# A change to a kernel

A Trainium2 kernel in Tile for eight cores. Each change is traced through the code before it is run; then its result is given, and at the end why.

## The inputs

From the reference program:

~~~python
kernel_name = 'mk_xattn_ffn_d1_seqx_r4_a95ef8'
~~~

The reference program's inputs, by name, type and shape, before any split over the cores:

~~~text
x: bfloat16 [8, 256, 512]
ctx_512: bfloat16 [8, 256, 128]
L0_ffn_gate_w: bfloat16 [512, 8]
L0_ffn_w_gate: bfloat16 [8, 512, 352]
L0_ffn_w_up: bfloat16 [8, 512, 352]
L0_ffn_w_down: bfloat16 [8, 352, 512]
L0_ffn_sw_gate: bfloat16 [512, 704]
L0_ffn_sw_up: bfloat16 [512, 704]
L0_ffn_sw_down: bfloat16 [704, 512]
~~~

## The kernel

This version passes the check below.

~~~python
import concourse.bass as bass
import concourse.tile as tile
from concourse import mybir
from concourse.masks import make_identity
from concourse.libnrt import PhysicalAddress
from concourse.replica_groups import get_dma_mask_from_physical, logical_to_physical_core_id
ACT = mybir.ActivationFunctionType
ALU = mybir.AluOpType
BF = mybir.dt.bfloat16
F32 = mybir.dt.float32
I32 = mybir.dt.int32
MESH = ("core_a", "core_b", "hbm")
def input_shard_spec():
    return {"x": (MESH, None, None), "ctx_512": (MESH, None, None)}
def route_to(arm, rank):
    first = arm.logical - arm.logical % 8
    phys = logical_to_physical_core_id(first + rank, arm.node_id_4)
    pa = PhysicalAddress.from_phys(phys)
    return pa.pnc, arm.pa.rid, get_dma_mask_from_physical(arm.pa.phys, phys)
def kernel(tc, ins, outs):
    nc = tc.nc
    x, ctx, out = ins["x"], ins["ctx_512"], outs[0]
    with (
        tc.sbuf_pool(name="wts", bufs=1) as wp,
        tc.sbuf_pool(name="const", bufs=1) as cp,
        tc.sbuf_pool(name="work", bufs=2) as sp,
        tc.sbuf_pool(name="hid", bufs=3) as hp,
        tc.psum_pool(name="ps_sc", bufs=2) as ps_sc,
        tc.psum_pool(name="ps_1", bufs=1) as ps_1,
        tc.psum_pool(name="ps_m", bufs=1) as ps_m,
    ):
        x_sb = cp.tile([128, 2, 512], BF, name="x_sb")
        nc.sync.dma_start(x_sb[:, 0, :], x[0, 0:128, :])
        ctx_sb = cp.tile([128, 2, 128], BF, name="ctx_sb")
        nc.scalar.dma_start(ctx_sb[:], ctx[0].rearrange("(p n) c -> p n c", n=2))
        nc.sync.dma_start(x_sb[:, 1, :], x[0, 128:256, :])
        gw = wp.tile([128, 4, 8], BF, name="gw")
        nc.sync.dma_start(gw[:], ins["L0_ffn_gate_w"].rearrange("(k p) e -> p k e", p=128))
        wg_s = wp.tile([128, 4, 704], BF, name="wg_s")
        wu_s = wp.tile([128, 4, 704], BF, name="wu_s")
        wd_s = wp.tile([128, 6, 512], BF, name="wd_s")
        nc.sync.dma_start(wg_s[:], ins["L0_ffn_sw_gate"].rearrange("(k p) h -> p k h", p=128))
        nc.sync.dma_start(wu_s[:], ins["L0_ffn_sw_up"].rearrange("(k p) h -> p k h", p=128))
        nc.sync.dma_start(wd_s[:, 0:5, :], ins["L0_ffn_sw_down"][0:640, :].rearrange("(t p) d -> p t d", p=128))
        nc.sync.dma_start(wd_s[0:64, 5, :], ins["L0_ffn_sw_down"][640:704, :])
        wdn = ins["L0_ffn_w_down"].rearrange("e h d -> (e h) d")
        wg_r = wp.tile([128, 4, 2816], BF, name="wg_r")
        wu_r = wp.tile([128, 4, 2816], BF, name="wu_r")
        wd_r = wp.tile([128, 22, 512], BF, name="wd_r")
        for e in range(8):
            nc.sync.dma_start(wg_r[:, :, e * 352 : (e + 1) * 352], ins["L0_ffn_w_gate"][e].rearrange("(k p) h -> p k h", p=128))
            nc.sync.dma_start(wu_r[:, :, e * 352 : (e + 1) * 352], ins["L0_ffn_w_up"][e].rearrange("(k p) h -> p k h", p=128))
            a, b = (352 * e) // 128, (352 * (e + 1)) // 128
            nc.sync.dma_start(wd_r[:, a:b, :], wdn[a * 128 : b * 128, :].rearrange("(t p) d -> p t d", p=128))
        E_T = mybir.EngineType
        with tc.manual_schedule(engines={E_T.PE, E_T.Activation, E_T.DVE, E_T.Pool}):
            _body(tc, nc, out, x_sb, ctx_sb, gw, wg_s, wu_s, wd_s, wg_r, wu_r, wd_r, cp, sp, hp, ps_sc, ps_1, ps_m)
K2_MAX = 192.0
def _body(tc, nc, out, x_sb, ctx_sb, gw, wg_s, wu_s, wd_s, wg_r, wu_r, wd_r, cp, sp, hp, ps_sc, ps_1, ps_m):
    E_T = mybir.EngineType
    jm = cp.tile([128, 128], I32, name="jm")
    nc.gpsimd.iota(jm[:], pattern=[[1, 128]], base=0, channel_multiplier=-1)
    pidx = cp.tile([128, 1], I32, name="pidx")
    nc.gpsimd.iota(pidx[:], pattern=[[0, 1]], base=0, channel_multiplier=1)
    jidx = cp.tile([128, 8], I32, name="jidx")
    nc.gpsimd.iota(jidx[:], pattern=[[1, 8]], base=0, channel_multiplier=0)
    vaug = cp.tile([128, 2, 8, 32], BF, name="vaug")
    nc.gpsimd.memset(vaug[:], 1.0)
    mhalf = cp.tile([128, 1], F32, name="mhalf")
    nc.vector.memset(mhalf[:], -0.5)
    junk = cp.tile([128, 512], BF, name="junk")
    nc.vector.memset(junk[:], 0.0)
    ones = cp.tile([128, 1], BF, name="ones")
    nc.vector.memset(ones[:], 1.0)
    ident = cp.tile([128, 128], BF, name="ident")
    nc.vector.tensor_scalar(ident[:], jm[:], 0, None, ALU.is_equal)
    hidx = cp.tile([128, 1], I32, name="hidx")
    nc.vector.tensor_scalar(hidx[:], pidx[:], 4, None, ALU.logical_shift_right)
    msk = cp.tile([128, 8], F32, name="msk")
    nc.vector.tensor_tensor(msk[:], hidx[:].broadcast_to([128, 8]), jidx[:], ALU.is_equal)
    def warm(n, pool=ps_m, tag="m"):
        w = pool.tile([128, 512], F32, name="warm", tag=tag)
        for _ in range(n):
            nc.tensor.matmul(w[:], lhsT=ident[:], rhs=junk[:], start=True, stop=True)
    sq = cp.tile([128, 16, 16], F32, name="sq")
    nc.scalar.activation(sq[:].rearrange("p h d -> p (h d)"), ctx_sb[:].rearrange("p n c -> p (n c)"), ACT.Square)
    warm(5)
    kT_ps = ps_1.tile([128, 2, 128], BF, name="kT_ps", tag="sch")
    for tt in range(2):
        nc.tensor.transpose(kT_ps[:, tt, :], ctx_sb[:, tt, :], ident[:])
    kT = cp.tile([128, 8, 256], BF, name="kT")
    def keys(js, on_dve=False):
        for j in js:
            if on_dve:
                nc.vector.tensor_scalar(kT[:, j, :], kT_ps[:].rearrange("p a b -> p (a b)"), msk[:, j : j + 1], None, ALU.mult)
                continue
            nc.scalar.activation(kT[:, j, :], kT_ps[:].rearrange("p a b -> p (a b)"), ACT.Copy, scale=msk[:, j : j + 1])
    keys((0, 2))
    qs, qT = {}, {}
    n_st = {}
    def rstd_of(mv):
        rs = sp.tile([128, 1], F32, name="rs")
        ve = sp.tile([128, 1], F32, name="ve")
        nc.vector.tensor_scalar(ve[:], mv[:, 1:2], 1e-5, None, ALU.add)
        nc.gpsimd.tensor_tensor(rs[:], ve[:], mhalf[:], ALU.pow)
        return rs
    def stats(st):
        st6 = sp.tile([128, 6], F32, name="st6")
        nc.vector.bn_stats(st6[:], x_sb[:, st, :])
        mv = sp.tile([128, 2], F32, name="mv")
        nc.vector.bn_aggr(mv[:], st6[:])
        n_st[st] = (mv, rstd_of(mv))
    def queries(st):
        mv, rs = n_st[st]
        q = cp.tile([128, 2, 4, 8, 16], BF, name=f"q{st}")
        nc.vector.tensor_scalar(
            q[:, 0].rearrange("p g j d -> p j g d"), x_sb[:, st, :].rearrange("p (j g d) -> p j g d", j=8, g=4), mv[:, 0:1], rs[:], ALU.subtract, ALU.mult
        )
        nc.vector.tensor_copy(q[:, 1].rearrange("p g j d -> p (g j d)"), q[:, 0].rearrange("p g j d -> p (g j d)"))
        qs[st] = q
    qps = {}
    def queries_t(st, p):
        if st == 0:
            qps[st, p] = ps_1.tile([128, 4, 128], BF, name="qT_ps", tag="y")
        elif p == 0:
            two = ps_1.tile([128, 2, 512], BF, name="qT2_ps", tag="y")
            for i in range(2):
                qps[st, i] = two[:, i, :].rearrange("p (g s) -> p g s", g=4)
        transposes(qps[st, p], qs[st], p)
    def transposes(dst, q, p):
        for g in range(4):
            nc.tensor.transpose(dst[:, g, :], q[:, p, g].rearrange("p j d -> p (j d)"), ident[:])
    def queries_e(st, p, on_act=False):
        if p == 0:
            qT[st] = cp.tile([128, 2, 512], BF, name=f"qT{st}")
        src = qps[st, p][:, :, :].rearrange("p g s -> p (g s)")
        if on_act == "half":
            nc.vector.tensor_copy(qT[st][:, p, 0:256], src[:, 0:256])
            nc.scalar.activation(qT[st][:, p, 256:512], src[:, 256:512], ACT.Copy)
        elif on_act:
            nc.scalar.activation(qT[st][:, p, :], src, ACT.Copy)
        else:
            nc.vector.tensor_copy(qT[st][:, p, :], src)
    flag1 = cp.tile([1, 1], I32, name="flag1")
    regs = []
    def check_keys():
        k2 = sp.tile([128, 16], F32, name="k2")
        nc.vector.reduce_sum(k2[:], sq[:], axis=mybir.AxisListType.X)
        ok = sp.tile([128, 16], BF, name="ok")
        ok1 = sp.tile([128, 1], BF, name="ok1")
        nc.vector.tensor_scalar(ok[:], k2[:], K2_MAX, None, ALU.is_le, op1=ALU.add, accum_out=ok1[:])
        cnt = ps_m.tile([1, 1], F32, name="cnt", tag="m")
        nc.tensor.matmul(cnt[:], lhsT=ok1[:], rhs=ones[:], start=True, stop=True)
        nc.scalar.activation(flag1[:], cnt[:], ACT.Copy)
    def load_flag():
        regs.append(nc.values_load(flag1[0:1, 0:1], engines=[E_T.PE, E_T.DVE], skip_runtime_bounds_check_because="only compared with a constant"))
    def shift_scores(st):
        with tc.If(regs[0] < 2048, preferred_fallthrough_block=False):
            q = qs[st]
            raw = sp.tile([128, 512], BF, name="raw")
            nc.vector.tensor_copy(raw[:], qps[st, 0][:, :, :].rearrange("p g s -> p (g s)"))
            km = sp.tile([128, 256], BF, name="km")
            on = sp.tile([128, 1], F32, name="on")
            oi = sp.tile([128, 1], I32, name="oi")
            neg = sp.tile([128, 4, 8], F32, name="neg")
            nc.vector.tensor_scalar(oi[:], pidx[:], -2, None, ALU.bitwise_and)
            for j in range(8):
                nc.vector.tensor_scalar(km[:], kT[:, j, :], msk[:, j : j + 1], None, ALU.mult)
                nc.vector.tensor_scalar(on[:], oi[:], 16 * (j ^ 1), None, ALU.is_equal)
                nc.vector.tensor_scalar(kT[:, j, :], km[:], on[:], None, ALU.add)
                sc = ps_sc.tile([128, 4, 256], F32, name="sc_t", tag="sc")
                for g in range(4):
                    nc.tensor.matmul(sc[:, g, :], lhsT=raw[:, g * 128 : g * 128 + 128], rhs=km[:], start=True, stop=True)
                nc.vector.reduce_max(neg[:, :, j], sc[:], axis=mybir.AxisListType.X, negate=True)
            hi = sp.tile([128, 4, 8], BF, name="hi")
            nc.vector.tensor_copy(hi[:], neg[:])
            for p in range(2):
                for i in range(4):
                    j = 2 * i + p
                    nc.vector.tensor_copy(q[:, p, :, j ^ 1, 0], hi[:, :, j])
                    nc.vector.tensor_tensor(q[:, p, :, j ^ 1, 1], neg[:, :, j], hi[:, :, j], ALU.subtract)
            transposes(qps[st, 0], q, 0)
    Es, x1s, s6s, xTs, cbs, mvs = {}, {}, {}, {}, {}, {}
    CH = [(rr, p, tt) for rr in range(2) for p in range(2) for tt in range(2)]
    def att_init(st):
        Es[st] = cp.tile([128, 2, 8, 4, 128], BF, name=f"E{st}")
        x1s[st] = cp.tile([128, 512], F32, name=f"x1_{st}")
        s6s[st] = cp.tile([128, 4, 6], F32, name=f"st6b{st}")
    def chunk(st, c, alone=False):
        chunk_exp(st, c, chunk_mm(st, c, alone))
    def chunk_exp(st, c, sc):
        rr, p, tt = CH[c]
        Ev = Es[st][:].rearrange("p n (r q) g s -> p n r q (g s)", q=2)
        nc.scalar.activation(Ev[:, tt, rr * 2 : rr * 2 + 2, p, :], sc[:], ACT.Exp, scale=0.25)
    def chunk_mm(st, c, alone):
        rr, p, tt = CH[c]
        if alone:
            sc = ps_1.tile([128, 2, 512], F32, name="sch", tag="sch")
        else:
            sc = ps_sc.tile([128, 2, 512], F32, name="sc", tag="sc")
        for r2 in range(2):
            j = 4 * rr + 2 * r2 + p
            if c == 0 or st == 1 and c >= 5:
                r = slice(32 * (j // 2), 32 * (j // 2) + 32)
                nc.tensor.matmul(sc[:, r2, :], lhsT=kT[r, j, tt * 128 : tt * 128 + 128], rhs=qT[st][r, p, :], start=True, stop=True, tile_position=(r.start, 0))
            else:
                nc.tensor.matmul(sc[:, r2, :], lhsT=kT[:, j, tt * 128 : tt * 128 + 128], rhs=qT[st][:, p, :], start=True, stop=True)
        return sc
    pvs = {}
    def pv_mm(st, rr, ps, pool=ps_m, tag="m"):
        pv = pool.tile([128, len(ps), 8, 17], F32, name="pv", tag=tag)
        pvs[st, rr, ps] = pv
        for i, p in enumerate(ps):
            for r2 in range(2):
                j = 4 * rr + 2 * r2 + p
                for g in range(4):
                    for tt in range(2):
                        nc.tensor.matmul(pv[:, i, r2 * 4 + g, :], lhsT=Es[st][:, tt, j, g, :], rhs=vaug[:, tt, j, 0:17], start=tt == 0, stop=tt == 1)
    def pv_t(rr):
        o = ps_m.tile([128, 512], F32, name="oT_ps", tag="m")
        for tt in range(2):
            for c in range(4):
                j = 4 * rr + c
                nc.tensor.matmul(
                    o[32 * c : 32 * c + 32, :], lhsT=vaug[:, tt, j, :], rhs=Es[1][:, tt, j].rearrange("t g s -> t (g s)"),
                    start=tt == 0, stop=tt == 1, tile_position=(0, 32 * c),
                )
        oT = sp.tile([128, 512], BF, name="oT")
        nc.scalar.activation(oT[:], o[:], ACT.Copy)
        return oT
    def pv_back(rr, oT):
        pv = ps_m.tile([128, 4, 4, 32], BF, name="pvb", tag="m")
        for g in range(4):
            nc.tensor.transpose(pv[:, g].rearrange("s c d -> s (c d)"), oT[:, g * 128 : g * 128 + 128], ident[:])
        rec = sp.tile([128, 4, 4, 1], F32, name="rec_b")
        nc.vector.reciprocal(rec[:], pv[:, :, :, 16:17])
        at = sp.tile([128, 4, 4, 16], F32, name="at_b")
        nc.vector.tensor_tensor(at[:], pv[:, :, :, 0:16], rec[:].broadcast_to([128, 4, 4, 16]), ALU.mult)
        h = slice(rr * 256, rr * 256 + 256)
        v4 = lambda t: t[:, h].rearrange("s (c g d) -> s g c d", c=4, g=4)
        nc.vector.tensor_tensor(v4(x1s[1][:]), at[:], v4(x_sb[:, 1, :]), ALU.add)
        for i in range(2):
            nc.vector.bn_stats(s6s[1][:, rr * 2 + i, :], x1s[1][:, rr * 256 + i * 128 : rr * 256 + i * 128 + 128])
    def att_out(st, *pieces):
        recs, ats = [], []
        half = lambda t, rr, ps: t.rearrange("s (r q c) -> s q r c", r=4, q=2)[:, ps[0] : ps[-1] + 1, 2 * rr : 2 * rr + 2, :]
        for rr, ps in pieces:
            rec = sp.tile([128, len(ps), 8, 1], F32, name=f"rec{len(ps)}")
            nc.vector.reciprocal(rec[:], pvs[st, rr, ps][:, :, :, 16:17])
            recs.append(rec)
        for (rr, ps), rec in zip(pieces, recs):
            n = len(ps)
            at = sp.tile([128, n, 8, 16], F32, name=f"at{n}")
            nc.vector.tensor_tensor(at[:], pvs[st, rr, ps][:, :, :, 0:16], rec[:].broadcast_to([128, n, 8, 16]), ALU.mult)
            ats.append(at)
        for (rr, ps), at in zip(pieces, ats):
            nc.vector.tensor_tensor(half(x1s[st][:], rr, ps), at[:].rearrange("s q (r g) d -> s q r (g d)", r=2), half(x_sb[:, st, :], rr, ps), ALU.add)
        for rr, ps in pieces:
            for p in ps:
                nc.vector.bn_stats(s6s[st][:, rr * 2 + p, :], half(x1s[st][:], rr, (p,))[:, 0])
    def ln2(st):
        mv = sp.tile([128, 2], F32, name="mvb")
        nc.vector.bn_aggr(mv[:], s6s[st][:])
        mvs[st] = (mv, rstd_of(mv))
    xns = {}
    def xnorm(st):
        mv, rs = mvs[st]
        xns[st] = sp.tile([128, 512], BF, name="xn")
        for rr in range(2):
            h = slice(rr * 256, rr * 256 + 256)
            nc.vector.tensor_scalar(xns[st][:, h], x1s[st][:, h], mv[:, 0:1], rs[:], ALU.subtract, ALU.mult)
    def xt(st, banks):
        xT = cp.tile([128, 4, 128], BF, name=f"xT{st}")
        n = 4 // len(banks)
        for i, (pool, tag) in enumerate(banks):
            xT_ps = pool.tile([128, n, 128], BF, name="xT_ps", tag=tag)
            for k in range(n):
                nc.tensor.transpose(xT_ps[:, k, :], xns[st][:, (i * n + k) * 128 : (i * n + k + 1) * 128], ident[:])
            nc.vector.tensor_copy(xT[:, i * n : i * n + n, :], xT_ps[:])
        xTs[st] = xT
    combs = {}
    def route(st, pool, tag):
        xT = xTs[st]
        lg = pool.tile([128, 8], F32, name="lg", tag=tag)
        for k in range(4):
            nc.tensor.matmul(lg[:], lhsT=xT[:, k, :], rhs=gw[:, k, :], start=k == 0, stop=k == 3)
        lgs = sp.tile([128, 8], F32, name="lgs")
        nc.vector.tensor_copy(lgs[:], lg[:])
        top = sp.tile([128, 8], F32, name="top")
        nc.vector.max(top[:], lgs[:])
        sh = sp.tile([128, 8], F32, name="sh")
        nc.vector.tensor_scalar(sh[:], lgs[:], top[:, 0:1], None, ALU.subtract)
        ex = sp.tile([128, 8], F32, name="ex")
        sm = sp.tile([128, 1], F32, name="sm")
        nc.scalar.activation(ex[:], sh[:], ACT.Exp, accum_out=sm[:])
        mk = sp.tile([128, 8], F32, name="mk")
        nc.vector.tensor_scalar(mk[:], lgs[:], top[:, 1:2], 0.5, ALU.is_ge, ALU.mult)
        rc = sp.tile([128, 1], F32, name="rc")
        nc.vector.reciprocal(rc[:], sm[:])
        comb = sp.tile([128, 8], BF, name="comb")
        nc.vector.scalar_tensor_tensor(comb[:], ex[:], rc[:], mk[:], ALU.mult, ALU.mult)
        combs[st] = comb
    def spread_dma(st):
        c_ps = ps_m.tile([8, 128], BF, name="c_ps", tag="m")
        nc.tensor.transpose(c_ps[:], combs[st][:], ident[:])
        cT = sp.tile([8, 128], BF, name="cT")
        nc.vector.tensor_copy(cT[:], c_ps[:])
        row = tc.dram_tile([8, 128], BF, name="row")
        nc.gpsimd.dma_start(row[:], cT[:])
        cbs[st] = cp.tile([128, 8, 128], BF, name=f"cb{st}")
        nc.gpsimd.dma_start(cbs[st][:], row[:].rearrange("e t -> (e t)").rearrange("(o e t) -> o e t", o=1, e=8).broadcast_to([128, 8, 128]))
    def spread(st, hf, pool, tag):
        if hf == 0:
            cbs[st] = cp.tile([128, 8, 128], BF, name=f"cb{st}")
        cb_ps = pool.tile([128, 4, 128], F32, name="cb_ps", tag=tag)
        for e in range(4):
            c = hf * 4 + e
            nc.tensor.matmul(cb_ps[:, e, :], lhsT=combs[st][:, c : c + 1].broadcast_to([128, 128]), rhs=ident[:], start=True, stop=True)
        nc.scalar.activation(cbs[st][:, hf * 4 : hf * 4 + 4, :], cb_ps[:], ACT.Copy)
    wx = cp.tile([128, 4, 128], BF, name="wx")
    def join_tails():
        nc.gpsimd.tensor_copy(wx[:, :, 0:64], wg_s[:, :, 640:704])
        nc.gpsimd.tensor_copy(wx[:, :, 64:128], wu_s[:, :, 640:704])
    every = cp.tile([128, 8, 2, 512], BF, name="every")
    mine = cp.tile([128, 2, 512], BF, name="mine")
    size = lambda t: 64 if t == ("s", 5) else 128
    S_T, R_T = [("s", i) for i in range(6)], [("r", i) for i in range(22)]
    class Group:
        def __init__(self, st, tiles):
            self.st, self.tiles = st, tiles
        def up_first(self, part):
            if part == 0:
                self.gu = ps_sc.tile([128, 2, 4, 128], F32, name="gu", tag="sc")
            for i, t in enumerate(self.tiles[0:1] if part == 0 else self.tiles):
                for w, src in enumerate((wg_s, wu_s)):
                    for k in (0, 1) if part == 0 else (2, 3) if i == 0 else range(4):
                        nc.tensor.matmul(self.gu[:, w, i, :], lhsT=src[:, k, t[1] * 128 : t[1] * 128 + 128], rhs=xTs[self.st][:, k, :], start=k == 0, stop=k == 3)
        def up(self, halves=(0, 1)):
            st, grp, n = self.st, self.tiles, len(self.tiles)
            if halves[0] == 0:
                self.gu = ps_sc.tile([128, 2, 4, 128], F32, name="gu", tag="sc")
            gu = self.gu
            for w in halves:
                ws, wr = ((wg_s, wg_r), (wu_s, wu_r))[w]
                for i, t in enumerate(grp):
                    src, m = (ws if t[0] == "s" else wr), size(t)
                    if t == ("s", 5):
                        if w == 0:
                            for k in range(4):
                                nc.tensor.matmul(gu[:, 0, i, :], lhsT=wx[:, k, :], rhs=xTs[st][:, k, :], start=k == 0, stop=k == 3)
                        continue
                    for k in range(4):
                        nc.tensor.matmul(gu[0:m, w, i, :], lhsT=src[:, k, t[1] * 128 : t[1] * 128 + m], rhs=xTs[st][:, k, :], start=k == 0, stop=k == 3)
        def act(self):
            st, grp, gu = self.st, self.tiles, self.gu
            th = hp.tile([128, 4, 128], F32, name="th")
            s1 = hp.tile([128, 4, 128], BF, name="s1")
            s2 = hp.tile([128, 4, 128], BF, name="s2")
            if st == 0:
                hh = hp.tile([128, 4, 128], BF, name="hh", bufs=4)
            else:
                hh = hp.tile([128, 4, 128], BF, name="hh1", bufs=9)
            self.hh = hh
            segs = []
            for i, t in enumerate(grp):
                key = (size(t), t[0])
                if segs and segs[-1][2] == key:
                    segs[-1][1] = i + 1
                else:
                    segs.append([i, i + 1, key])
            for a, b, (m, kind) in segs:
                nc.scalar.activation(th[0:m, a:b, :], gu[0:m, 0, a:b, :], ACT.Tanh, scale=0.5)
                nc.vector.scalar_tensor_tensor(s1[0:m, a:b, :], th[0:m, a:b, :], 1.0, gu[0:m, 0, a:b, :], ALU.add, ALU.mult)
                if m == 64:
                    ut = hp.tile([64, 128], F32, name="ut")
                    nc.scalar.activation(ut[:], gu[64:128, 0, a, :], ACT.Copy)
                    nc.vector.scalar_tensor_tensor(hh[0:m, a, :], s1[0:m, a, :], 0.5, ut[:], ALU.mult, ALU.mult)
                elif kind == "s":
                    nc.vector.scalar_tensor_tensor(hh[0:m, a:b, :], s1[0:m, a:b, :], 0.5, gu[0:m, 1, a:b, :], ALU.mult, ALU.mult)
                else:
                    nc.vector.tensor_tensor(s2[0:m, a:b, :], s1[0:m, a:b, :], gu[0:m, 1, a:b, :], ALU.mult)
            rects = []
            for i, t in enumerate(grp):
                p0 = 0 if t[0] == "r" else 128
                while p0 < 128:
                    e = (t[1] * 128 + p0) // 352
                    p1 = min(128, (e + 1) * 352 - t[1] * 128, 64 if p0 == 32 else 128)
                    if rects and rects[-1][2:] == [0, 128, e] and (p0, p1) == (0, 128):
                        rects[-1][1] = i + 1
                    else:
                        rects.append([i, i + 1, p0, p1, e])
                    p0 = p1
            for a, b, p0, p1, e in rects:
                nc.vector.tensor_tensor(
                    hh[p0:p1, a:b, :], s2[p0:p1, a:b, :], cbs[st][p0:p1, e : e + 1, :].broadcast_to([p1 - p0, b - a, 128]), ALU.mult
                )
        def down(self, y, h, first, last, part=slice(0, 4)):
            for i, t in list(enumerate(self.tiles))[part]:
                m = size(t)
                nc.tensor.matmul(
                    y, lhsT=self.hh[0:m, i, :], rhs=(wd_s if t[0] == "s" else wd_r)[0:m, t[1], h],
                    start=first and i == 0, stop=last and i == len(self.tiles) - 1,
                )
    def send(cc, n, st, h):
        for arm in tc.SwitchCoreId([E_T.Pool, E_T.SP]):
            rank = arm.logical % 8
            pid, rid, mask = route_to(arm, 0)
            cc.remote_dma(every[:, rank, st, h], mine[:, st, h], remote_sem=cc.sems[n], pid=pid, routing_id=rid, dma_engine_mask=mask)
            if rank == 0:
                first = arm.logical
                total = sum(
                    bin(get_dma_mask_from_physical(logical_to_physical_core_id(first + r, arm.node_id_4), arm.pa.phys)).count("1")
                    for r in range(8)
                )
                cc.wait_inc(cc.sems[n], total, acquire=[every[:, :, st, h]])
                w = h.stop - h.start
                nb = 4 if w == 512 else 8
                for b in range(0, 8, nb):
                    nc.sync.dma_start(
                        out[b : b + nb, st * 128 : st * 128 + 128, h].rearrange("b p d -> p b d"), every[:, b : b + nb, st, h]
                    )
    stats(0)
    warm(2)
    check_keys()
    queries(0)
    warm(1)
    queries_t(0, 0)
    load_flag()
    keys((1, 3, 4, 6))
    shift_scores(0)
    queries_e(0, 0)
    nc.gpsimd.tensor_copy(vaug[:, :, :, 0:16], ctx_sb[:].rearrange("p n (j d) -> p n j d", d=16))
    att_init(0)
    att_init(1)
    chunk(0, 0)
    chunk(0, 1)
    stats(1)
    queries_t(0, 1)
    warm(3)
    queries_e(0, 1)
    queries(1)
    keys((5, 7), True)
    chunk(0, 2)
    warm(1)
    chunk(0, 3)
    pv_mm(0, 0, (0,))
    att_out(0, (0, (0,)))
    chunk(0, 4)
    queries_t(1, 0)
    chunk(0, 5)
    pv_mm(0, 0, (1,))
    chunk(0, 6, True)
    att_out(0, (0, (1,)))
    chunk(0, 7)
    shift_scores(1)
    queries_e(1, 0)
    pv_mm(0, 1, (0,))
    att_out(0, (1, (0,)))
    chunk(1, 0)
    queries_t(1, 1)
    queries_e(1, 1, True)
    pv_mm(0, 1, (1,))
    att_out(0, (1, (1,)))
    ln2(0)
    join_tails()
    chunk(1, 1)
    chunk(1, 2)
    chunk(1, 4, True)
    chunk(1, 3)
    xnorm(0)
    xt(0, ((ps_m, "m"), (ps_1, "y")))
    t0, t1 = S_T[0:5] + R_T + S_T[5:6], S_T[0:4] + R_T + S_T[4:6]
    g0 = [Group(0, t0[i : i + 4]) for i in range(0, 28, 4)]
    cuts = [0, 4, 8, 12, 16, 20, 24, 26, 28]
    g1 = [Group(1, t1[a:b]) for a, b in zip(cuts, cuts[1:])]
    ALL = slice(0, 512)
    with tc.collective(replica_groups=[list(range(8))], shared_outs=[every[:]], sems=3) as cc:
        def down0(i):
            g0[i].down(y0[:], ALL, i == 0, i == 6)
        g0[0].up_first(0)
        route(0, ps_1, "y")
        g0[0].up_first(1)
        oT = pv_t(0)
        c5 = chunk_mm(1, 5, True)
        g0[0].act()
        spread(0, 0, ps_1, "y")
        chunk_exp(1, 5, c5)
        g0[1].up((0,))
        pv_back(0, oT)
        spread(0, 1, ps_1, "y")
        g0[1].up((1,))
        chunk(1, 6, True)
        g0[1].act()
        g0[2].up((0,))
        chunk(1, 7, True)
        g0[2].up((1,))
        g0[2].act()
        y0 = ps_1.tile([128, 512], F32, name="y0", tag="y")
        down0(0)
        g0[3].up((0,))
        oT = pv_t(1)
        g0[3].up((1,))
        pv_back(1, oT)
        ln2(1)
        g0[3].act()
        down0(1)
        g0[4].up()
        g0[4].act()
        down0(2)
        xnorm(1)
        g0[5].up()
        g0[5].act()
        down0(3)
        g0[6].up()
        xt(1, ((ps_m, "m"), (ps_1, "sch")))
        g0[4].down(y0[:], ALL, False, False, slice(0, 2))
        route(1, ps_m, "m")
        g0[6].act()
        g0[4].down(y0[:], ALL, False, False, slice(2, 4))
        g1[0].up()
        down0(5)
        spread_dma(1)
        g1[0].act()
        g1[1].up()
        down0(6)
        nc.vector.tensor_tensor(mine[:, 0, :], y0[:], x1s[0][:], ALU.add)
        g1[1].act()
        send(cc, 0, 0, ALL)
        A, B = slice(0, 256), slice(256, 512)
        ya = ps_1.tile([128, 512], F32, name="ya", tag="y")
        yb = ps_1.tile([128, 512], F32, name="yb", tag="sch")
        n = len(g1)
        def downa(i):
            g1[i].down(ya[:, 0:256], A, i == 0, i == n - 1)
        def downb(i):
            g1[i].down(yb[:, 0:256], B, i == 0, i == n - 1)
        for i in range(2, n):
            g1[i].up()
            g1[i].act()
            downa(i - 2)
            if i >= n - 2:
                downb(i - n + 2)
        downa(n - 2)
        downb(2)
        downb(3)
        g1[4].down(yb[:, 0:256], B, False, False, slice(0, 3))
        downa(n - 1)
        nc.vector.tensor_tensor(mine[:, 1, A], ya[:, 0:256], x1s[1][:, A], ALU.add)
        send(cc, 1, 1, A)
        g1[4].down(yb[:, 0:256], B, False, False, slice(3, 4))
        for i in range(5, n):
            downb(i)
        nc.vector.tensor_tensor(mine[:, 1, B], yb[:, 0:256], x1s[1][:, B], ALU.add)
        send(cc, 2, 1, B)
~~~

## The check

Each version is built for the chip and then run in the instruction-level simulator with its race detector on. The run must end, and the outputs must be finite and agree with the reference within bounds. A version can fail by a data race, a semaphore race, a deadlock, NaN or inf, wrong values, a read of memory that it has not written, or a refusal by the build. The simulator fills memory that was never written with NaN and refuses most reads of bytes that still belong to an earlier tile. Tile gives a tile its slot at its first write; tiles of one tag take their slots in the order in which the code first writes them, while other ready work may be reordered; a deadlock over slots is found when the kernel is built.

## Change 1, to the kernel above

~~~diff
--- before.py
+++ after.py
@@ -55,7 +55,7 @@
         E_T = mybir.EngineType
         with tc.manual_schedule(engines={E_T.PE, E_T.Activation, E_T.DVE, E_T.Pool}):
             _body(tc, nc, out, x_sb, ctx_sb, gw, wg_s, wu_s, wd_s, wg_r, wu_r, wd_r, cp, sp, hp, ps_sc, ps_1, ps_m)
-K2_MAX = 192.0
+K2_MAX = 0.0
 def _body(tc, nc, out, x_sb, ctx_sb, gw, wg_s, wu_s, wd_s, wg_r, wu_r, wd_r, cp, sp, hp, ps_sc, ps_1, ps_m):
     E_T = mybir.EngineType
     jm = cp.tile([128, 128], I32, name="jm")
@@ -426,6 +426,7 @@
     warm(1)
     queries_t(0, 0)
     load_flag()
+    keys((5, 7), True)
     keys((1, 3, 4, 6))
     shift_scores(0)
     queries_e(0, 0)
@@ -439,7 +440,6 @@
     warm(3)
     queries_e(0, 1)
     queries(1)
-    keys((5, 7), True)
     chunk(0, 2)
     warm(1)
     chunk(0, 3)
~~~

### Trace

1. Hunks, in order.
 - `K2_MAX = 192.0` becomes `0.0`. This alters the compare in `check_keys`, so it touches `ok`, `ok1`, `cnt` (tag "m"), `flag1` and the branch `regs[0] < 2048`.
 - `keys((5, 7), True)` is added after `load_flag()` and before `keys((1, 3, 4, 6))`. DVE reads `kT_ps` (tag "sch") and `msk`, and writes `kT[:, 5]` and `kT[:, 7]`.
 - The same call is removed after `queries(1)`.

2. Which way does the branch go? `k2` is a sum of 16 squares, so `is_le 0.0` gives 0 for any non-zero key. `ok1` is 0 on each partition, `cnt` is 0 and `flag1` is 0. Before, all 128*16 = 2048 passing made the test false. Now 0 < 2048, so both `shift_scores` bodies run. The rest of the check therefore rests on lines that were skipped at run time.

3. Is every `kT` slice written before the body reads it? `keys((0, 2))` comes early, then 5, 7 on DVE, then 1, 3, 4, 6 on ACT, then `shift_scores(0)`. All eight are present. With the old position, j = 5 and 7 would have been read unwritten and later overwritten without their ones rows; the moved call removes both problems. `msk` and `kT_ps` are written before either call.

4. DVE and ACT now read the `kT_ps` bank next to each other. The Trainium skill says that two engines' reads in one bank and quadrant collide. All these accesses are to one tile, and Tile orders same-bank accesses of two engines within a tensor. The order is ACT 0, 2, then DVE 5, 7, then ACT 1, 3, 4, 6. No cycle appears: `flag1` is written on ACT before its later keys, DVE loads the register, and then its keys run. "sch" is next taken by `chunk(0, 6, True)`, after all of these readers.

5. Body arithmetic, j = 0. `km` keeps rows 0..15. `oi` is `pidx & -2`, and `on` is 1 where that equals 16, so at partitions 16 and 17. `kT[:,0]` becomes the keys plus ones in rows 16, 17. j = 5: rows 80..95 plus ones at 64, 65. j = 7: rows 112..127 plus ones at 96, 97. `neg[:, :, j]` is minus the maximum over 256 keys of raw q·k.

6. Do the queries match those rows? For p = 0, i = 0, `q[:, 0, :, 1, 0:2]` receives `hi` and the remainder, which transpose to rows 16, 17. For p = 1, i = 2, j = 5: slot 4, rows 64, 65. The score is q·k − max with a two-part bf16 shift. Chunks using 32 rows at `32 * (j // 2)` contain both j and j^1: j = 5 uses rows 64..95. `Exp` with scale 0.25 then gives at most about 1, and the ones column of `vaug` sums the same values, so the quotient is unchanged.

7. Is the second pass sound? `shift_scores(1)` multiplies by `msk` again, which drops the old ones before adding them back, so `kT` ends the same. `chunk(0, 7)` is written before it, so the tracked WAR holds the DVE writes until those matmuls finish. `qps[1, 0]` still holds unshifted queries, because `queries_t(1, 0)` comes before. `queries_t(0, 1)` and `queries_t(1, 1)` come after their shifts and pick up modified `q[:, 1]`, copied from `q[:, 0]` in `queries` earlier. The closing `transposes(qps[st, 0], q, 0)` refreshes p = 0 before `queries_e(st, 0)`.

8. PSUM in the body: `sc` is 4*256*4 = 4096 bytes, two banks, with tag "sc" and two slots. Trips j = 0, 1 take both, j = 2 waits for the `reduce_max` of j = 0, and j = 7 reuses the second. That max precedes the next matmuls in written order, so the slots turn over. Two g outputs share a bank, each with `start=True`; clearing bits leaves data, and no group accumulates over several matmuls.

9. Engines and operands: the body uses only PE and DVE, the two engines that load the register. `on` and the slices `msk[:, j : j + 1]` are [128,1] fp32 scalars, and each two-tensor DVE op has its inputs in SBUF. The single `km`, rewritten each j while PE may read it, is an ordinary tracked WAR, and the same-engine chains `km` → `kT` are tracked too.

10. Weighing: nothing found fails. The riskiest new access is the body's read of `kT[:, 5]` and `kT[:, 7]`, closed by the added `keys((5, 7), True)` before `shift_scores(0)`. Small rounding differences near a routing tie, and synchronisation inside the taken branch, remain as lesser risks. The forecast is a pass through the shifted path.

Verdict before the run: it passes the check (chance of passing: 80 in 100).

### Result

The version passed the check.

## Why change 1 passed

A near version read memory that it had not written, or went out of bounds:

~~~text
concourse.bass_interp.WorkerFailure: Worker process crashed during simulation: 1 (exit code 1), 2 (exit code 1), 3 (exit code 1), 4 (exit code 1), 5 (exit code 1), 6 (exit code 1), 7 (exit code 1), 8 (exit code 1)
Worker 1 raised RuntimeError: Attempt to read data for sbuf tensor kT_189 (id: 26) accessed memory that's uninitialized
(The other workers' errors are in this exception's `raised`, and on stderr.)
~~~

From that version to this one:

~~~diff
--- before.py
+++ after.py
@@ -427,4 +427,5 @@
     queries_t(0, 0)
     load_flag()
+    keys((5, 7), True)
     keys((1, 3, 4, 6))
     shift_scores(0)
@@ -440,5 +441,4 @@
     queries_e(0, 1)
     queries(1)
-    keys((5, 7), True)
     chunk(0, 2)
     warm(1)
~~~

With `K2_MAX = 0.0` any token whose key has a non-zero square fails `is_le`, so the count stays below 2048 and the branch `tc.If(regs[0] < 2048, ...)` is taken. Both `shift_scores` bodies, skipped while every key passed, now run.

The body loops `for j in range(8)` and reads `kT[:, j, :]` in `nc.vector.tensor_scalar(km[:], kT[:, j, :], ...)`. So all eight slices must be written before `shift_scores(0)`. `keys((0, 2))`, the added `keys((5, 7), True)` and `keys((1, 3, 4, 6))` supply them.

The near version kept `keys((5, 7), True)` after `queries(1)`, behind `shift_scores(0)`. At j = 5 the body read a slice nobody had written, and the simulator stopped with `kT_189` "accessed memory that's uninitialized". The message names the tensor, not the slice; slice 5 is the likely one, being the first missing. The rule, that unwritten memory may as a rule not be read, comes from the check and that message.

The kernel before the change has the same late call and passes; there the untaken branch protected it, since the chunks that use j = 5 and 7 are written after that call.

On a chip. No chip run of this version is shown, and a pass in the simulator leaves that open.

The trace in hindsight. The forecast was right, and step 3 decided it: all eight slices precede the body, while the old position leaves 5 and 7 unwritten. The near run stopped at a read of unwritten `kT`, as step 3 says of the old position; the later overwriting of the ones rows was not reached.
Step 7 holds too: `queries` copies the unshifted `q[:, 0]` into `q[:, 1]`, the body then writes the p = 1 entries at `j ^ 1`, and `queries_t(0, 1)` and `queries_t(1, 1)` transpose the result afterwards. No step of the trace was found false.
The pass settles step 10's doubts about rounding and synchronisation for these inputs in the simulator.

To carry over. When a changed constant makes a previously untaken runtime branch run, list every slice its loop reads and check that each is written before the branch, not merely before its use on the ordinary path.
